# A change to a kernel

A Trainium2 kernel in Tile. Each change is traced through the code before it is run; then its result is given, and at the end why.

## The reference

~~~python
import numpy as np
import jax
import jax.numpy as jnp
def _softmax(x, axis=-1):
    return jax.nn.softmax(x, axis=axis)
def _gelu(x):
    return jax.nn.gelu(x, approximate=True)
def _silu(x):
    return jax.nn.silu(x)
def _sigmoid(x):
    return jax.nn.sigmoid(x)
def _layernorm(x, axis=-1, eps=1e-5):
    m = jnp.mean(x, axis=axis, keepdims=True)
    v = jnp.var(x, axis=axis, keepdims=True)
    return (x - m) / jnp.sqrt(v + eps)
def _scatter_add(tgt, idx, src, axis=0):
    return tgt.at[idx].add(src)
def _segment_sum(src, seg, n):
    return jax.ops.segment_sum(src, seg, n)
kernel_name = 'mk_rec_standalone_d1_rec_5d73a8'
def setup_inputs(seed: int = 0):
    np.random.seed(seed)
    _w = jnp.asarray
    def _rec_inputs():
        import jax
        import jax.numpy as jnp
        _rk = jax.random.key(seed)
        r_feat = -0.000292821 + 1.00034 * jax.random.normal(jax.random.fold_in(_rk, 1), (16384, 256), jnp.float32)
        r_bids = jax.random.randint(jax.random.fold_in(_rk, 2), (16384,), 0, 8, jnp.int32)
        return r_feat, r_bids
    r_feat, r_bids = _rec_inputs()
    def _L0_rec_setup():
        import jax, jax.numpy as jnp
        import numpy as np
        B = 8
        LMAX = 3072
        IN_DIM = 256
        RED = 8
        EPS = 1e-05
        NEG = -1000000000.0
        key = jax.random.key(seed)
        ks = jax.random.split(key, 8)
        N = 16384
        d = IN_DIM
        dqk = d // RED
        feat = jax.random.normal(ks[0], (N, d), jnp.float32)
        bids = jnp.sort(jax.random.randint(ks[1], (N,), 0, B)).astype(jnp.int32)
        s = 1.0 / np.sqrt(d)
        Wq = jax.random.normal(ks[2], (d, dqk), jnp.float32) * s
        Wk = jax.random.normal(ks[3], (d, dqk), jnp.float32) * s
        Wv = jax.random.normal(ks[4], (d, d), jnp.float32) * s
        Wt = jax.random.normal(ks[5], (d, d), jnp.float32) * s
        gamma = jnp.ones((d,), jnp.float32)
        beta = jnp.zeros((d,), jnp.float32)
        return {'feat': feat, 'bids': bids, 'Wq': Wq, 'Wk': Wk, 'Wv': Wv, 'Wt': Wt, 'gamma': gamma, 'beta': beta}
    _L0_rec_all = _L0_rec_setup()
    _L0_rec_in = {k: v for k, v in _L0_rec_all.items() if k in ('Wq', 'Wk', 'Wv', 'Wt', 'gamma', 'beta', )}
    del _L0_rec_all
    return {
        "r_feat": r_feat,
        "r_bids": r_bids,
        "L0_rec_Wq": _L0_rec_in["Wq"],
        "L0_rec_Wk": _L0_rec_in["Wk"],
        "L0_rec_Wv": _L0_rec_in["Wv"],
        "L0_rec_Wt": _L0_rec_in["Wt"],
        "L0_rec_gamma": _L0_rec_in["gamma"],
        "L0_rec_beta": _L0_rec_in["beta"],
    }
def reference(r_feat, r_bids, L0_rec_Wq, L0_rec_Wk, L0_rec_Wv, L0_rec_Wt, L0_rec_gamma, L0_rec_beta):
    import jax
    import jax.numpy as jnp
    def _L0_rec_ref(feat, bids, Wq, Wk, Wv, Wt, gamma, beta):
        import jax, jax.numpy as jnp
        import numpy as np
        B = 8
        LMAX = 3072
        IN_DIM = 256
        RED = 8
        EPS = 1e-05
        NEG = -1000000000.0
        N, d = feat.shape
        q = feat @ Wq
        k = feat @ Wk
        v = feat @ Wv
        starts = jnp.searchsorted(bids, jnp.arange(B, dtype=bids.dtype))
        pos = jnp.arange(N, dtype=bids.dtype) - starts[bids]
        def pad(x):
            return jnp.zeros((B, LMAX, x.shape[-1]), x.dtype).at[bids, pos].set(x)
        qp, kp, vp = (pad(q), pad(k), pad(v))
        mask = jnp.zeros((B, LMAX), bool).at[bids, pos].set(True)
        scores = jnp.einsum('bld,bmd->blm', qp, kp)
        scores = jnp.where(mask[:, None, :], scores, NEG)
        attn = jax.nn.softmax(scores, axis=-1)
        rp = jnp.einsum('blm,bmd->bld', attn, vp)
        r = rp[bids, pos]
        t = r @ Wt
        mu = t.mean(axis=0)
        var = t.var(axis=0)
        tn = (t - mu) / jnp.sqrt(var + EPS) * gamma + beta
        return feat + jax.nn.relu(tn)
    y = _L0_rec_ref(r_feat, r_bids, L0_rec_Wq, L0_rec_Wk, L0_rec_Wv, L0_rec_Wt, L0_rec_gamma, L0_rec_beta)
    return y
~~~

## The kernel

This version passes the check below. Parts that the changes do not touch are left out, as marked.

~~~python
from contextlib import ExitStack
import concourse.bass as bass
import concourse.tile as tile
from concourse import mybir
from concourse.bass import ds, ts
from concourse.masks import make_identity
from concourse._compat import with_exitstack
F32 = mybir.dt.float32
I32 = mybir.dt.int32
BF16 = mybir.dt.bfloat16
F16 = mybir.dt.float16
F8 = mybir.dt.float8e4
# ... lines 13 to 17 left out
P = 128
NB = 8
# ... lines 20 to 22 left out
CH = 512
CT = CH // P
CAP = (LMAX // CH + 1) * CH
FT = 6
FW = FT * P
# ... lines 28 to 43 left out
):
    nc = tc.nc
    N, D = feat.shape
    DQ = wq.shape[1]
    J = N // P
    DH = D // P
    assert J == P and N == P * J and DH == 2 and DQ == 32
    const = ctx.enter_context(tc.tile_pool(name="const", bufs=1))
# ... lines 52 to 56 left out
    ident = const.tile([P, P], F32, name="ident")
# ... lines 58 to 64 left out
    eps_t = const.tile([P, 1], F32, name="eps_t")
    nc.vector.memset(eps_t, EPS)
    ridx = const.tile([P, J], I32, name="ridx")
    with ExitStack() as att:
        keep = att.enter_context(tc.tile_pool(name="keep", bufs=1))
# ... lines 70 to 74 left out
        wvt = keep.tile([P, DH, D], F32, name="wvt")
        with ExitStack() as prep:
            pp = prep.enter_context(tc.tile_pool(name="prep", bufs=1))
# ... lines 78 to 104 left out
            irow = pp.tile([P, P], F32, name="irow")
# ... lines 106 to 113 left out
            shift = pp.tile([P, P], F32, name="shift")
# ... lines 115 to 156 left out
            sel = pp.tile([NB, P], F32, name="sel")
# ... lines 158 to 190 left out
            def tmp(name):
                return pp.tile([P, J], F32, name=name)
# ... lines 193 to 227 left out
            gbase = pp.tile([P, NB], F32, name="gbase")
# ... lines 229 to 253 left out
            edge = pp.tile([P, 2, NB], F32, name="edge")
            for side, (a, c) in enumerate(((0, -LMAX), (LMAX - 1, -1))):
                at, at2 = tmp(f"at{side}"), tmp(f"at2{side}")
# ... lines 257 to 268 left out
            zrow = pp.tile([P, NB], F32, name="zrow")
# ... lines 270 to 284 left out
        seg = att.enter_context(tc.tile_pool(name="seg", bufs=1))
        work = att.enter_context(tc.tile_pool(name="work", bufs=2))
# ... lines 287 to 291 left out
        acc = seg.tile([P, CT, D], F32, name="acc")
        den = seg.tile([P, CT], F32, name="den")
        nmax = seg.tile([P, CT], F32, name="nmax")
        for b in range(NB):
# ... lines 296 to 315 left out
            with tc.tile_pool(name=f"psA{b}", bufs=2, space=PSUM) as psA:
                with tc.For_i(0, n_chunks) as c:
# ... lines 318 to 326 left out
                    xT = work.tile([P, DH, CH], F32, tag="xT", name=f"xT{b}")
# ... lines 328 to 401 left out
    GT = 8
    fin = ctx.enter_context(tc.tile_pool(name="fin", bufs=1))
    io = ctx.enter_context(tc.tile_pool(name="io", bufs=3))
    psF = ctx.enter_context(tc.tile_pool(name="psF", bufs=1, space=PSUM))
    tt = [fin.tile([P, GT, D], F32, name=f"tt{g}") for g in range(J // GT)]
    stat = {k: fin.tile([P, D], F32, name=k) for k in ("mean", "scale")}
# ... lines 408 to 419 left out
    ps_m = psF.tile([P, 2, D], F32, name="ps_m")
# ... lines 421 to 434 left out
    for g in range(J // GT):
        nc.vector.tensor_tensor(tt[g], tt[g], over_tokens(stat["mean"]), ALU.subtract)
        sq = io.tile([P, GT, D], F32, tag="y", name=f"sq{g}")
# ... lines 438 to 442 left out
    nc.vector.tensor_mul(stat["scale"], stat["scale"], gamma_bc)
# ... lines 444 to 449 left out
        nc.vector.tensor_tensor(y, tt[g], over_tokens(stat["scale"]), ALU.mult)
# ... lines 451 to 453 left out
ENGINES = ("PE", "ACT", "DVE", "POOL", "SP")
RINGS = {"POOL": 48, "SP": 40, "ACT": 16}
class Op:
    __slots__ = (
        "n", "eng", "emit", "dma", "when", "seq", "waits", "needed", "bit", "val",
        "know", "slot", "loose", "carrier", "quiet",
    )
class Program:
    def __init__(self, nc):
# ... lines 463 to 473 left out
        self.loose, self.done = nc.alloc_semaphore("of_rows"), nc.alloc_semaphore("groups_done")
# ... lines 475 to 504 left out
        o.eng, o.emit, o.dma, o.when = eng, emit, dma, self.when
# ... lines 506 to 605 left out
    def values_of_waits(self):
# ... lines 607 to 627 left out
        done, at = set(), {e: 0 for e in ENGINES}
        moved = True
        while moved:
            moved = False
            for e, ops in order.items():
                while at[e] < len(ops) and all(d.carrier in done for d in ops[at[e]].waits):
# ... lines 634 to 636 left out
        for e, ops in order.items():
            assert at[e] == len(ops), (e, at[e], len(ops), [(d.eng, d.n) for d in ops[at[e]].waits])
        return order
    def run(self):
# ... lines 641 to 662 left out
        def stream(eng):
            ops = order[eng]
            def go(e):
                k = 0
                while k < len(ops):
# ... lines 668 to 672 left out
                    end = k
# ... lines 674 to 689 left out
        self.pg, self.when = pg, when
    def __enter__(self):
        self.old, self.pg.when = self.pg.when, self.when
    def __exit__(self, *_):
        self.pg.when = self.old
class Fast(Program):
    def given(self, e, k):
        return _Given(self, (e, k))
    def mm(self, out, lhsT, rhs, start=True, stop=True):
        return self.op(
            "PE", lambda e: e.matmul(out, lhsT, rhs, start=start, stop=stop, skip_group_check=True),
            [lhsT, rhs], [out],
        )
    def tr(self, out, in_, ident):
        return self.op("PE", lambda e: e.transpose(out, in_, ident), [in_, ident], [out])
    def act(self, out, in_, func, bias=0.0, scale=1.0):
        more = [x for x in (bias, scale) if not isinstance(x, (int, float))]
        return self.op(
            "ACT", lambda e: e.activation(out, in_, func, bias=bias, scale=scale), [in_, *more], [out]
        )
    def copy(self, eng, out, in_):
        if eng == "ACT":
            return self.op("ACT", lambda e: e.copy(out, in_), [in_], [out])
        return self.op(eng, lambda e: e.tensor_copy(out, in_), [in_], [out])
    def tt(self, out, a, b, op, eng="DVE"):
        return self.op(eng, lambda e: e.tensor_tensor(out, a, b, op), [a, b], [out])
    def ts(self, out, a, s1, op0, s2=None, op1=ALU.bypass, accum=None, eng="DVE"):
        more = [x for x in (s1, s2) if x is not None and not isinstance(x, (int, float))]
        outs = [out] if accum is None else [out, accum]
        return self.op(
            eng,
            lambda e: e.tensor_scalar(
                out, a, s1, s2, op0, op1, accum_out=accum, **({"saturate": False} if out.dtype == F8 else {})
            )
            if accum is not None
            else e.tensor_scalar(out, a, s1, s2, op0, op1),
            [a, *more], outs,
        )
    def stt(self, out, a, s, b, op0, op1, accum=None):
        more = [s] if not isinstance(s, (int, float)) else []
        outs = [out] if accum is None else [out, accum]
        return self.op(
            "DVE",
            lambda e: e.scalar_tensor_tensor(out, a, s, b, op0, op1, accum_out=accum)
            if accum is not None
            else e.scalar_tensor_tensor(out, a, s, b, op0, op1),
            [a, b, *more], outs,
        )
    def red(self, out, in_, op=ALU.add):
        return self.op("DVE", lambda e: e.tensor_reduce(out, in_, AX.X, op), [in_], [out])
    def scan(self, out, a, b):
        return self.op(
            "DVE", lambda e: e.tensor_tensor_scan(out, a, b, 0.0, ALU.mult, ALU.add), [a, b], [out]
        )
    def recip(self, out, in_):
        return self.op("DVE", lambda e: e.reciprocal(out, in_), [in_], [out])
    def tr32(self, out, in_):
        return self.op("DVE", lambda e: e.transpose(out, in_), [in_], [out])
    def set(self, eng, out, value):
        return self.op(eng, lambda e: e.memset(out, value), [], [out])
# ... lines 750 to 757 left out
    def dma(self, queue, out, in_, after=()):
        return self.op(queue, lambda e: e.dma_start(out, in_), [in_], [out], dma=True, after=after)
# ... lines 760 to 777 left out
def fast_path(nc, feat, bids, wq, wk, wv, wt, gamma, beta, out, bad):
    N, D = feat.shape
    DQ = wq.shape[1]
    J = N // P
    DH = D // P
    assert J == P and N == P * J and DH == 2 and DQ == 32
    GT = 8
    NG = J // GT
    NL = NB + 1
    TT = NB * FT
    TS = TT - 2
    EDGE = (NB - 2) * FW + 4 * P
    QA, QB = 4 * P, 2 * P
    pg = Fast(nc)
# ... lines 792 to 794 left out
    end = start
    plan = []
    def at(name, shape, dtype, off):
        h = nc.alloc_sbuf_tensor_at(name, shape, dtype, offset=off)
        pg.place(h, "SB", off, mybir.dt.size(dtype))
        return h
    def new(name, shape, dtype=F32):
        nonlocal end
        size = mybir.dt.size(dtype)
        for d in shape[1:]:
            size *= d
        plan.append((name, shape, dtype, end))
        h = at(name, shape, dtype, end)
        end += size + -size % 32
        return h
    def many(name, n, w=1):
        return cut(new(name, [P, n * w]), *[w] * n)
    def cut(h, *widths):
        ends = [sum(widths[: i + 1]) for i in range(len(widths))]
        return [h[:, x - w : x] for x, w in zip(ends, widths)]
    def addr(h):
        return pg.where[h.name][1]
    def slot_of(e, u):
        return e * FT + u - (2 if e else 0)
    def tiles_of(e):
        return FT if e else 4
    rooms = [new(f"room{i}", [P, GT, D]) for i in range(5)]
    xs = new("xs", [P, TS, D])
    hot = new("hot", [P, NG // 2, GT, P], F8)
    SQ = 4
    tk = new("tk", [P, TS + SQ, D])
    sq = [tk[:, TS + i, :] for i in range(SQ)]
    vs, k = [None] * 2, [None] * 2
    at_end = addr(tk) + TS * D * 4
    pb = new("pb", [P, FT, QB])
    vs[1] = new("vs1", [P, FT, D + 1])
    at_scores = end
# ... lines 832 to 841 stand in the diff
    it16 = new("it16", [P, FT * P], F16)
    irow, jc, turn_of = new("irow", [P, P]), new("jc", [P, FT]), new("turn_of", [1, NG])
# ... lines 844 to 875 stand in the diff
    cnt7, ew = new("cnt7", [P, 2, 2]), new("ew", [P, 2, FT])
    hc, s7 = new("hc", [P, NG // 2]), new("s7", [P, 2, 2])
    mask, idx = new("mask", [P, TT]), new("idx", [P, TT + LT], I32)
    reads_r, rdens = new("reads_r", [P, TT]), new("rdens", [P, TT])
    rid_f, one_b = new("rid_f", [P, 2, LT]), new("one_b", [P, 1], BF16)
# ... lines 881 to 889 stand in the diff
    we = new("we", [P, P])
    tmp_at = addr(tk) + (3 * FT - 4) * D * 4
    tmp_end = addr(tk) + TS * D * 4
    def tmp(name, shape, dtype=F32):
        nonlocal tmp_at
        size = mybir.dt.size(dtype)
        for d in shape[1:]:
            size *= d
        h = at(name, shape, dtype, tmp_at)
        tmp_at += size + -size % 32
        assert tmp_at <= tmp_end
        return h
    wv_sb, wt_sb, wvT = tmp("wv_sb", [P, DH, D]), tmp("wt_sb", [P, DH, D]), tmp("wvT", [P, DH, D])
    zt = tmp("zt", [P, D])
    b_i, bs_i = (tmp(x, [P, J], I32) for x in ("b_i", "bs_i"))
    tri, onesb, sm, sa, sc_ = (
        tmp("tri", [P, P], BF16), tmp("onesb", [P, P], BF16), tmp("sm", [P, P]), tmp("sa", [P, P]),
        tmp("sc", [P, P]),
    )
    dif, shf = tmp("dif", [P, P], BF16), tmp("shf", [P, P], BF16)
    bs_f, own0, own1, neg = (tmp(x, [P, J]) for x in ("bs_f", "own0", "own1", "neg"))
    nwi, wfl = tmp("nwi", [P, 2], I32), tmp("wfl", [P, 2])
# ... lines 912 to 918 stand in the diff
    b_f, tok, same, own = (tmp(x, [P, J]) for x in ("b_f", "tok", "same", "own"))
    lose, row = (tmp(x, [P, J]) for x in ("lose", "row"))
    pci = tmp("pci", [P, 1], I32)
    st_bc, st_lo, st_hi = (tmp(x, [P, NB]) for x in ("st_bc", "st_lo", "st_hi"))
    at1, at2 = tmp("at1", [P, J]), tmp("at2", [P, J])
    at_h = tmp("at_h", [P, J], BF16)
    pos, below, above = tmp("pos", [P, J]), tmp("below", [P, J]), tmp("above", [P, J])
    row_i = tmp("row_i", [P, J], I32)
    g16, gcmp = tmp("g16", [1, NG]), tmp("gcmp", [1, NB, NG])
    gcmp2 = at("gcmp2", [1, NB, NG], F32, addr(row))
    from_, past = tmp("from_", [1, 10]), tmp("past", [1, 10])
    tcmp, tcmp2 = tmp("tcmp", [1, 10, NG]), tmp("tcmp2", [1, 10, NG])
    grp, parts_i = tmp("grp", [1, NB]), tmp("parts_i", [P, 1], I32)
    assert end >= at_lists + 8192
    room.enter_context(nc.sbuf_tensor("arena", [P, (end - start + 31) // 4], F32))
# ... lines 934 to 938 left out
    ps_s, ps_o, ps_m = bank[0:4], bank[4:6], bank[6:8]
    turn = [0]
    def nb():
        turn[0] += 1
        return ps_m[turn[0] % 2]
    ORDER = (0, 1, 2, 3, 4, 5, 6, 15, 14, 13, 12, 7, 8, 9, 10, 11)
    t_rows = nc.dram_tensor("t_rows", [NB * FW, D], F32, kind="Internal").ap()
    row_of = nc.dram_tensor("row_of", [N, 1], I32, kind="Internal").ap()
    edge_of = nc.dram_tensor("edge_of", [N], BF16, kind="Internal").ap()
    def over_j(x, n=NB):
        return x.unsqueeze(2).to_broadcast([P, n, J])
    def over_e(x, n=NB):
        return x.unsqueeze(1).to_broadcast([P, n, J])
# ... lines 952 to 955 left out
    pg.dma("SP", b_i[:], bids2)
    pg.dma("SP", w4[:, :, 0:DQ], wq.rearrange("(h p) m -> p h m", p=P))
    pg.dma("SP", w4[:, :, 3 * DQ : 4 * DQ], wk.rearrange("(h p) m -> p h m", p=P))
    pg.dma("ACT", wv_sb[:], wv.rearrange("(h p) m -> p h m", p=P))
    pg.dma("ACT", wt_sb[:], wt.rearrange("(h p) m -> p h m", p=P))
    pg.iota(irow[:], [[1, P]], 0)
    pg.iota(pcol[:], [[0, 1]], 1)
    pg.set("POOL", zt[:], 0.0)
    pg.iota(pci[:], [[0, 1]], 1)
    pg.iota(ecol[:], [[1, NB]], 0)
    pg.iota(it16[:], [[1, FT * P]], 0)
    pg.iota(rcol[:], [[P, FT]], 1)
    pg.iota(tok[:], [[1, J]], J)
    pg.set("DVE", ones[:], 1.0)
    pg.set("DVE", onesb[:], 1.0)
    pg.set("DVE", one_b[:], 1.0)
    pg.set("DVE", bs_i[96:P, :], -1)
    pg.ts(tri[:], irow[:], pcol[:], ALU.is_gt)
    pg.ts(pm[:], pcol[:], float(PS), ALU.is_lt)
    pg.ts(shf[:], irow[:], pcol[:], ALU.subtract, 1.0, ALU.is_equal)
    pg.stt(dif[:], irow[:], pcol[:], shf[:], ALU.is_equal, ALU.subtract)
    pg.ts(dl[:, :, J : J + 1], pcol[:].unsqueeze(1).to_broadcast([P, 2, 1]), 0.0, ALU.is_gt, float(J), ALU.mult)
    pg.ts(nwi[:, 0:1], pci[:], -1, ALU.mult)
    pg.tt(nwi[:, 0:1], nwi[:, 0:1], pci[:], ALU.bitwise_and)
    pg.copy("DVE", wfl[:, 0:1], nwi[:, 0:1])
    pg.tt(wfl[:, 1:2], pcol[:], wfl[:, 0:1], ALU.subtract)
# ... lines 982 to 984 left out
    def blank(h):
        for b in bank[h]:
            pg.copy(
                "ACT", b[:].rearrange("p (n c) -> p n c", n=4), ones[:].unsqueeze(1).to_broadcast([P, 4, P])
            )
    def zero_rows(e):
        n = tiles_of(e)
        pg.copy(
            "ACT", xs[:, slot_of(e, 0) : slot_of(e, 0) + n, :], zt[:].unsqueeze(1).to_broadcast([P, n, D])
        )
    zero_rows(0)
    blank(slice(4, 6))
    pg.dma("SP", bs_i[0 : P - PS, :], bids2[PS:P, :])
    pg.set("POOL", reads_r[:], 0.0)
# ... lines 999 to 1012 stand in the diff
        n = hi - lo
        ps = ps or nb()
        last = lm[:, lo:hi, J - 1 : J].rearrange("p e x -> p (e x)")
        pg.mm(ps[:, 0:n], tri[:], last)
        pg.mm(ps[:, n : 2 * n], onesb[:], last)
        def first():
            pg.copy("DVE", cbeg[:, lo:hi], ps[:, 0:n])
        def then():
            pg.copy("DVE", n_bc[:, lo:hi], ps[:, n : 2 * n])
            pg.ts(n_1[:, lo:hi], ps[:, n : 2 * n], 1.0, ALU.max)
        def last_():
            up = min(hi, NB)
            pg.ts(armf[:, lo:up], n_bc[0:1, lo:up], 4.0 * P, ALU.is_ge)
            pg.stt(tiles_i[:, lo:up], n_bc[0:1, lo:up], 5.0 * P, armf[:, lo:up], ALU.is_ge, ALU.add)
        return first, then, last_
    def spread(e, ps=None, eng="ACT"):
        b = (ps or nb())[:, QB : QB + J]
        pg.mm(b, dif[:], lm[:, e, :], start=True, stop=False)
        pg.mm(b, shf[:], lm[:, e, J - 1 : J].to_broadcast([P, J]), start=False, stop=True)
        pg.copy(eng, dl[:, e % 2, 0:J], b)
    def list_tests(e, T, part=None):
# ... lines 1034 to 1037 left out
        if e < NB:
            at_ = e * FT
            pg.ts(mask[:, at_ : at_ + T], rcol[:, 0:T], n_1[:, e : e + 1], ALU.is_ge, NEG, ALU.mult)
            pg.ts(reads_r[:, at_ : at_ + T], rcol[:, 0:T], n_bc[:, e : e + 1], ALU.is_lt)
    came = {}
    def list_half(e, h, ps):
# ... lines 1044 to 1046 left out
        for t in range(n):
            c = 3 * h + t
            pg.mm(pc[:, t, :], ge[:, e % 2, c * P : (c + 1) * P], dl[:, e % 2, 0 : J + 1])
        def finish():
            for t in range(n):
                c = 3 * h + t
                pg.ts(
                    junk[t % 2][:], pc[:, t, 0:J], rcol[:, c : c + 1], ALU.is_le, None, ALU.add,
# ... lines 1055 to 1060 left out
            for t in range(3 * h, 3 * h + n):
                if e < NB:
                    came[e] = pg.gather(
                        xs[:, slot_of(e, t), :], feat, idx[:, at_ + t : at_ + t + 1], N, track=False
                    )
        return finish
    def present(e, t):
        return ExitStack() if t < 4 else pg.given(e, t - 4)
# ... lines 1069 to 1246 left out
    pg.copy("DVE", st_bc[:], sB[:, 0:NB])
    pg.ts(st_lo[:], st_bc[:], -float(LMAX), ALU.add)
    pg.ts(st_hi[:], st_bc[:], float(LMAX), ALU.add)
    pg.ts(rc[:], n_bc[:, 0:1], float(P), ALU.min, 1.0, ALU.max)
    pg.recip(rc[:], rc[:])
    def owners(e):
        pg.ts(own1[:], b_f[:], float(e), ALU.is_equal)
        pg.stt(own1[:], tok[:], st_lo[:, e : e + 1], own1[:], ALU.is_ge, ALU.mult)
        pg.stt(own1[:], tok[:], st_hi[:, e : e + 1], own1[:], ALU.is_lt, ALU.mult)
        pg.stt(lose[:], tok[:], st_bc[:, e : e + 1], same[:], ALU.is_lt, ALU.mult)
        pg.tt(lose[:], lose[:], own1[:], ALU.mult)
        pg.tt(own1[:], own1[:], lose[:], ALU.subtract)
        pg.scan(lm[:, e, 0:J], ones[:], own1[:])
    bx = [bank[0], bank[1]]
    def turned(t):
        for h in range(DH):
            pg.tr(bx[h][:, t * P : (t + 1) * P], xs[:, t, h * P : (h + 1) * P], ident[:])
# ... lines 1264 to 1266 left out
    pg.ts(negx[:], xsum[:], rc[:], ALU.mult, -1.0, ALU.mult)
    wv_wt(0)
    turned(1)
    for h in range(DH):
        pg.mm(sA[:, 0:1], w4[:, h, :], negx[:, h : h + 1], start=(h == 0), stop=(h == 1))
# ... lines 1272 to 1281 left out
    pg.ts(cqk[:], sA[:, 0:1], -1.0, ALU.mult)
# ... lines 1283 to 1289 left out
    h1()
    last_()
    for e in range(2, NB):
        pg.dma(
            "SP", xs[:, slot_of(e, 0) : slot_of(e, 0) + FT, :], zt[:].unsqueeze(1).to_broadcast([P, FT, D]),
            [came[1]],
        )
    pg.dma(
# ... lines 1298 to 1303 stand in the diff
    pg.set("POOL", ridl[:], NB * FW)
    pg.set("POOL", crow[:], 30000)
    for i, g in enumerate(ORDER):
        pg.set("POOL", turn_of[:, g : g + 1], float(i + 1))
    values(0, 0)
    scores(0, 0, range(4))
    values(0, 1)
# ... lines 1311 to 1317 stand in the diff
            if work:
                work.pop(0)()
    def everyone():
        def a():
            pg.tt(m3[:], over_e(b_f[:]), over_j(ecol[:]), ALU.is_equal)
        def b():
            pg.tt(w3[:], m3[:], over_j(st_bc[:]), ALU.mult)
        def c():
            by_token(pos[:], w3[:])
            pg.tt(pos[:], tok[:], pos[:], ALU.subtract)
        def d():
# ... lines 1329 to 1331 left out
            pg.tt(lose[:], neg[:], below[:], ALU.subtract)
# ... lines 1333 to 1345 left out
    def numbers():
        T2 = 4 + FT
        def by_e(x):
            return x.unsqueeze(2).to_broadcast([1, NB, NG])
        def by_g(x):
            return x.unsqueeze(1).to_broadcast([1, NB, NG])
        def by_t(x):
            return x.unsqueeze(2).to_broadcast([1, T2, NG])
        def all_g(x):
            return x.unsqueeze(1).to_broadcast([1, T2, NG])
        def a():
            pg.ts(g16[:], irow[0:1, 0:NG], float(GT * P), ALU.mult)
            pg.tt(gcmp[:], by_e(st_hi[0:1, :]), by_g(g16[:]), ALU.is_gt)
            pg.ts(g16[:], g16[:], float(GT * P), ALU.add)
# ... lines 1360 to 1363 left out
        def c():
            pg.set("DVE", past[:], float(N))
            pg.copy("DVE", from_[:, 0:4], idx[0:1, 0:4])
            pg.copy("DVE", from_[:, 4:10], idx[0:1, FT : 2 * FT])
            pg.copy("DVE", past[:, 0:3], idx[0:1, 1:4])
            pg.copy("DVE", past[:, 4:9], idx[0:1, FT + 1 : 2 * FT])
        def d():
            pg.tt(tcmp[:], all_g(g16[:]), by_t(from_[:]), ALU.is_gt)
            pg.ts(past[:], past[:], float(GT * P), ALU.add)
            pg.tt(tcmp2[:], by_t(past[:]), all_g(g16[:]), ALU.is_ge)
        def f():
            pg.tt(tcmp[:], tcmp[:], tcmp2[:], ALU.mult)
            for lo, hi in ((0, 4), (4, T2)):
                pg.tt(
                    tcmp[:, lo:hi, :], tcmp[:, lo:hi, :],
                    gcmp[:, lo // 4 : lo // 4 + 1, :].to_broadcast([1, hi - lo, NG]), ALU.mult,
# ... lines 1380 to 1389 left out
        def i():
            pg.copy("DVE", armf[:, 1:NB], tiles_i[:, 1:NB])
# ... lines 1392 to 1394 left out
        def j():
            pg.ts(over[:, 0:1], n_bc[:, 0:1], 4.0 * P, ALU.is_ge)
            pg.ts(over[:, 1:NB], n_bc[:, 1:NB], float(FW), ALU.is_ge)
            pg.ts(over[:, NB:NL], n_bc[:, NB:NL], float(LW), ALU.is_ge)
        return [a, b, c, d, f, g, h, i, j]
    def tables():
        def a():
            pg.ts(frow[:], ecol[:], float(FW), ALU.mult)
            pg.stt(gbase[:], frow[:], 1.0, cbeg[:, 0:NB], ALU.subtract, ALU.add)
            pg.tt(w3[:], lm[:, 0:NB, 0:J], over_j(gbase[:]), ALU.add)
        def b():
            pg.tt(w3[:], w3[:], o3[:], ALU.mult)
        def c():
            by_token(row[:], w3[:])
            pg.ts(at1[:], own[:], 30000.0, ALU.mult)
            pg.tt(row_i[:], row[:], at1[:], ALU.add)
            pg.dma("SP", row_of.rearrange("(p j) x -> p (j x)", j=J), row_i[:])
# ... lines 1412 to 1420 stand in the diff
            pg.stt(off[:], parts_i[:], -float(LMAX) / (2 * NB), off[:], ALU.mult, ALU.add)
            pg.stt(
                pick[:, 0:NB], irow[:, 0:NB], e8[:], st_bc[:], ALU.is_equal, ALU.mult, accum=first_p[:]
            )
            pg.tt(off[:], off[:], first_p[:], ALU.add)
            pg.ts(first_p[:], off[:], 0.0, ALU.is_lt, 4.0 * N, ALU.mult)
            pg.tt(cidx[:], off[0:32, :], first_p[0:32, :], ALU.add)
            pg.ts(eof[:, 0:1], e8[:], float(FW), ALU.mult)
            pg.ts(eof[:, 1:2], e8[:], float(FW), ALU.mult, float(FW), ALU.add)
            pg.ts(parts_i[:], pci[:], 2 * NB - 1, ALU.bitwise_and)
            pg.copy("DVE", emod[:], parts_i[:])
            pg.ts(parts_i[:], pci[:], 6 * NB, ALU.bitwise_and)
            pg.ts(later[:, 0:1], parts_i[:], float(2 * NB), ALU.is_ge)
            pg.ts(later[:, 1:2], parts_i[:], float(4 * NB), ALU.is_ge)
            pg.ts(ehot[:], parts_i[:], float(6 * NB), ALU.is_ge, 99.0, ALU.mult)
            pg.tt(ehot[:], ehot[:], emod[:], ALU.add)
            pg.gather(crow[:], row_of, cidx[:], N)
        def g():
            pg.ts(cown[:], crow[:], eof[0:32, 0:1], ALU.is_ge)
            pg.stt(cown[:], crow[:], eof[0:32, 1:2], cown[:], ALU.is_lt, ALU.mult)
            pg.stt(cown[:], crow[:], 1.0, cown[:], ALU.add, ALU.mult)
            pg.ts(cdiag[:], irow[0:32, 0 : 2 * NB], emod[0:32, :], ALU.is_equal, cown[:], ALU.mult)
            ps = nb()
            pg.mm(ps[:, 0 : 2 * NB], ones[0:32, :], cdiag[:])
            e_ps = ps[:, 0 : 2 * NB].rearrange("p (s e) -> p s e", s=2)
            pg.ts(edge[:], e_ps, 0.0, ALU.is_equal)
            pg.stt(zrow[:], frow[:], 1.0, n_bc[:, 0:NB], ALU.add, ALU.add)
            for side in range(2):
                pg.tt(edge[:, side, :], edge[:, side, :], zrow[:], ALU.mult)
            pg.tt(edge[:], edge[:], e_ps, ALU.add)
            pg.stt(
                pick[:], irow[:, 0 : 2 * NB], emod[:], edge[:].rearrange("p s e -> p (s e)"),
                ALU.is_equal, ALU.mult, accum=ecf[:],
            )
            pg.ts(zrow[:, 0:1], ecf[:], float(EDGE), ALU.is_gt, float(N), ALU.mult)
            pg.stt(eidx[:], ecf[:], 1.0, zrow[:, 0:1], ALU.subtract, ALU.add)
        def counts():
            pg.red(wc[:], hc[:])
            pg.ts(first_p[:], later[:, 0:1], -1.0, ALU.mult, 1.0, ALU.add)
            pg.ts(we[:], ones_n[:], wc[:], ALU.mult, first_p[:], ALU.mult)
            for side in range(2):
                for i in range(2):
                    pg.ts(s7[:, side, i : i + 1], emod[:], float(side * NB + NB - 1 - i), ALU.is_equal)
            ps = nb()
            pg.mm(ps[:, 0:4], we[:], s7[:].rearrange("p s i -> p (s i)"))
            pg.ts(cnt7[:].rearrange("p s i -> p (s i)"), ps[:, 0:4], float(N), ALU.mult)
            for i in (1, 0):
                e, lo = NB - 1 - i, 4 * i
                pg.ts(e7[:], edge[:, :, e], float(e * FW + 1), ALU.subtract)
                for side in range(2):
                    pg.ts(
                        ew[:, side, lo:FT], rcol[:, lo:FT], e7[:, side : side + 1], ALU.is_equal,
                        cnt7[:, side, i : i + 1], ALU.mult,
                    )
                weights = reads_r[:, e * FT + lo : (e + 1) * FT]
                for side in range(2):
                    pg.tt(weights, weights, ew[:, side, lo:FT], ALU.add)
        def h():
            pg.ts(at1[:], b_f[:], 99.0, ALU.subtract)
            pg.tt(at2[:], at1[:], below[:], ALU.mult)
            pg.stt(at1[:], at1[:], float(NB), above[:], ALU.add, ALU.mult)
            pg.stt(
                at_h[:].rearrange("p (i b) -> p b i", i=GT), at2[:].rearrange("p (b i) -> p b i", i=GT), 99.0,
                at1[:].rearrange("p (b i) -> p b i", i=GT), ALU.add, ALU.add,
# ... lines 1485 to 1498 stand in the diff
        for t in range(LT):
            pg.gather(ridl[:, t : t + 1], row_of, idxo[:, t : t + 1], N)
        for t in range(LT):
            pg.gather(xl[:, t, :], feat, idx[:, TT + t : TT + t + 1], N, track=False)
    ps_d = [ps_o[t % 2][:, 384 + t * 2 * FT : 384 + (t + 1) * 2 * FT] for t in range(LT)]
    def doubles(t):
        if t == 0:
            for i in range(2):
                pg.ts(rid_f[:, i, :], ridl[:], -float((NB - 2 + i) * FW), ALU.add)
        for i in range(2):
            pg.ts(ge[:, i, :], it16[:], rid_f[:, i, t : t + 1], ALU.is_equal)
    def doubled(t):
        for m in range(2 * FT):
            pg.mm(ps_d[t][:, m : m + 1], ge[:, m // FT, m % FT * P : (m % FT + 1) * P], one_b[:])
    def weigh():
        last_two = reads_r[:, (NB - 2) * FT : TT]
        for t in range(LT):
            pg.tt(last_two, last_two, ps_d[t], ALU.add)
    def one_hot():
        C = NG // 2
        def part(c):
            def go():
                x = eb[c % 2]
                for r in range(2):
                    pg.dma(
                        "SP", x[64 * r : 64 * r + 64, :],
                        edge_of[ORDER[2 * c + r] * GT * P : (ORDER[2 * c + r] + 1) * GT * P].unsqueeze(0).to_broadcast(
                            [64, GT * P]
                        ),
                    )
            def end():
                pg.ts(
                    hot[:, c, :, :].rearrange("e i (a b) -> e i a b", a=GT),
                    eb[c % 2][:].rearrange("e (a i b) -> e i a b", a=GT, i=GT), ehot[:], ALU.is_equal,
                    None, ALU.add, accum=hc[:, c : c + 1],
                )
            return go, end
# ... lines 1536 to 1542 left out
    feat3 = feat.rearrange("(g p i) d -> g p i d", p=P, i=GT)
    out3 = out.rearrange("(g p i) d -> g p i d", p=P, i=GT)
    def group_in(i, after=()):
        pg.dma("SP", fb[i % NF][:], feat3[ORDER[i]], after)
    def repeated(t):
        pg.act(rsq[:], tl[:, t, :], AF.Square)
        pg.tt(acc[:, 0, :], acc[:, 0, :], tl[:, t, :], ALU.add)
# ... lines 1550 to 1563 left out
    for e in range(NB - 1):
# ... lines 1565 to 1574 left out
        for u in range(FT):
# ... lines 1576 to 1618 left out
            if u == 0:
                if ahead < NB:
                    second()
                if e == NB - 2:
                    for t in range(LT):
                        pg.gather(tl[:, t, :], t_rows[0 : (NB - 2) * FW, :], ridl[:, t : t + 1], (NB - 2) * FW)
                    group_in(5)
# ... lines 1626 to 1629 left out
                xt_rest(n)
                project(n, 0)
                if e:
                    scores(e, 1, None)
            if u == 3:
                project(n, 1)
                pg.set("DVE", spot2[:], 0.0)
                scores(n, 0, range(4))
# ... lines 1638 to 1643 stand in the diff
            ready = []
            if e > 2 and beside:
                beside.pop(0)()
            if u < tiles_of(e):
                lag.append((e, u))
            for _ in range(0 if e == 0 else 2 if u % 2 else 1):
                if lag:
                    square(*lag[0])
                    ready.append(lag.pop(0))
            if e == 0 and u in (1, 5):
                pg.copy("ACT", spot[:], ones[:, 0:1])
            if (e, u) in EARLY:
                group_in(EARLY.index((e, u)))
            if e == NB - 2 and u == 4:
                pg.gather(ecat[:, 0, :], t_rows[0:EDGE, :], eidx[:], EDGE)
# ... lines 1659 to 1662 left out
            if e == 4 and u == 3:
                pg.set("POOL", tk[:, TS - 2 : TS, :], 0.0)
            if e == 5 and u == 3:
                pg.register("POOL", "writes", writes[:], 16 * (6 * NB + LT), 16 * (4 * NB + LT - 1))
                pg.register("POOL", "lastg", lastg[:], NG, 1)
                pg.register("POOL", "third", third_l[:], 1)
                for e_ in range(NB):
                    pg.register("POOL", ("g", e_), upto[0:1, e_ : e_ + 1], NG, 1)
                    for t_ in range(4 if e_ < 2 else 0):
                        x = 4 * e_ + t_
                        pg.register("POOL", ("t", e_, t_), upto_t[0:1, x : x + 1], NG, 1)
                    if e_:
# ... lines 1675 to 1690 stand in the diff
            moments(*ready.pop())
        attended(e, u)
        if u == 0:
            repeated_too()
        if u == 1:
            scores(e, 1, None)
        for x in ready:
# ... lines 1698 to 1710 stand in the diff
    group_in(9)
    for u in (4, 5):
# ... lines 1713 to 1737 stand in the diff
            pg.mm(unit_banks[n][:], ident[:], unit(*first_units[n]), start=True, stop=False)
    first_in(0, 2)
    blocks = []
    for e_ in range(NB):
        for lo in (0, 2, 4)[0 : 3 if e_ else 2]:
            m = slot_of(e_, lo)
            blocks.append((e_, lo, tk[:, m : m + 2, :], xs[:, m : m + 2, :]))
    for lo, hi in ((0, 2), (2, LT)):
        blocks.append((0, 0, tl[:, lo:hi, :], xl[:, lo:hi, :]))
    turned_rows = [at(f"turned_rows{i}", [P, DH, 2, P], F32, addr(eb[i])) for i in range(2)]
    def forth(n):
        e, lo, y, _ = blocks[n]
        into, w = bank[4 + n % 2], y.shape[1]
        for t in range(w):
            with present(e, lo + t):
                for h in range(DH):
                    at0 = (h * 2 + t) * P
                    pg.tr(into[:, at0 : at0 + P], y[:, t, h * P : (h + 1) * P], ident[:])
    def cut_off(n):
        e, lo, y, _ = blocks[n]
        into, w = bank[4 + n % 2], y.shape[1]
        with present(e, lo):
            for h in range(DH):
                pg.act(
                    turned_rows[n % 2][:, h, 0:w, :],
                    into[:, h * 2 * P : (h * 2 + w) * P].rearrange("p (t c) -> p t c", t=w), AF.Relu,
                    bias=of_channel[:, DH + h : DH + h + 1], scale=of_channel[:, h : h + 1],
                )
            free = pg.when is None
        if not free:
            pg.copy("ACT", spot[:], ones[:, 0:1])
    def back(n):
        e, lo, y, x = blocks[n]
        into, w = bank[6], y.shape[1]
        for t in range(w):
            with present(e, lo + t):
                for h in range(DH):
                    at0 = (t * 2 + h) * P
                    pg.tr(into[:, at0 : at0 + P], turned_rows[n % 2][:, h, t, :], ident[:])
    def joined(n):
        e, lo, y, x = blocks[n]
        into, w = bank[6], y.shape[1]
        with present(e, lo):
            pg.tt(y, x, into[:, 0 : w * D].rearrange("p (t d) -> p t d", t=w), ALU.add)
# ... lines 1782 to 1822 stand in the diff
    done = pg.done
    def finish(w):
        pg.op("SP", lambda e: e.sem_inc(done, 1), [], [], after=[w])
    stores, counted = [], 0
    all_units = [(i, x) for i in range(NG) for x in range(0, GT, 2)]
    AHEAD = 4
    def by_scalar(i, x):
        return x in ((2, 6) if i == 0 else (6,))
    def produce(n):
# ... lines 1832 to 1835 left out
        begun = (i, x) in first_units
        if by_scalar(i, x) and not begun:
            pg.mm(pf[:], ident[:], unit(i, x), start=True, stop=False)
        for u in range(2):
            pg.mm(
                pf[:, u * D : (u + 1) * D], hot[:, i // 2, x + u, :], y3[:, i % 2, :],
# ... lines 1842 to 1852 left out
    for c in range(NG // 2):
        for r in range(2):
            i = 2 * c + r
            for s_, step in enumerate(steps_of(i)):
                n, x = i * (GT // 2) + s_, 2 * s_
# ... lines 1858 to 1866 left out
                if by_scalar(i, x):
                    pg.copy("ACT", unit(i, x), pf[:])
                elif (i, x) in first_units:
                    pg.copy("DVE", unit(i, x), pf[:])
# ... lines 1871 to 1892 left out
    def stored(key):
        pg.op("POOL", lambda x: (x.wait_ge(done, 1), x.wait_ge(done, pg.regs[("POOL", key)])), [], [])
# ... lines 1895 to 1909 left out
    pg.op("POOL", lambda x: (x.wait_ge(done, 1), x.wait_ge(done, pg.regs[("POOL", "lastg")])), [], [])
# ... lines 1911 to 1919 left out
    nc.gpsimd.wait_ge(pg.loose, pg.regs[("POOL", "writes")])
# ... lines 1921 to 1967 left out
~~~

## The check

Each version is built for the chip and then run in the instruction-level simulator with its race detector on. The run must end, and the outputs must be finite and agree with the reference within bounds. A version can fail by a data race, a semaphore race, a deadlock, NaN or inf, wrong values, a read of memory that it has not written, or a refusal by the build. The simulator fills memory that was never written with NaN and refuses most reads of bytes that still belong to an earlier tile. Tile gives a tile its slot at its first write; tiles of one tag take their slots in the order in which the code first writes them, while other ready work may be reordered; a deadlock over slots is found when the kernel is built. The race detector takes semaphore waits and drains, with what follows from them, as order. Queue order serves between TensorE's matmuls and transposes, except in the row-tile case below; on another engine it does not order a compute instruction's write after an earlier compute instruction's read, whatever the distance. It also counts as data races, when nothing orders them, two engines on one PSUM bank and 32-partition quadrant, reads included; two matmuls from different row tiles of one tiling mode into one bank and quadrant; and two Pool instructions in which different Q7 cores both read or both write the same 16 partitions, the cores being counted from each operand's start partition. A wait on an engine's compute instruction covers its earlier compute instructions. Most reads of SBUF or PSUM bytes last written under another tensor's name are refused, padding included.

## Change 1, to the kernel above

~~~diff
--- before.py
+++ after.py
@@ -832,10 +832,10 @@
     q, k[1] = new("q", [P, FT * P]), new("k1", [P, 2, P])
     pa = new("pa", [P, 4, FT, P])
     at_values = end
-    k[0] = new("k0", [P, 2, P])
-    w4, wvt = new("w4", [P, DH, P]), new("wvt", [P, DH, D])
-    xT = new("xT", [P, DH, FT * P])
     vs[0] = new("vs0", [P, FT, D + 1])
+    k[0], w4 = new("k0", [P, 2, P]), new("w4", [P, DH, P])
+    at_turned = end
+    wvt, xT = new("wvt", [P, DH, D]), new("xT", [P, DH, FT * P])
     at_lists = end
     lm, dl = new("lm", [P, NL, J], BF16), new("dl", [P, 2, J + 2], BF16)
     ge = new("ge", [P, 2, FT * P], BF16)
@@ -844,32 +844,31 @@
     crow, cown, cidx = new("crow", [32, 1], I32), new("cown", [32, 1]), new("cidx", [32, 1], I32)
     cdiag = new("cdiag", [32, 2 * NB])
     free_at = [addr(x) for x in rooms] + [at_lists]
-    for x in (at_values, at_scores):
-        free_at += [x, x + 8192]
-    free_at += [at_end + 8192, at_end]
+    free_at += [at_values, at_turned, at_scores, at_scores + 8192, at_end + 8192, at_end]
+    assert at_turned >= at_values + 8192 and at_lists >= at_turned + 8192
     NF = len(free_at)
     fb = [at(f"f{i}", [P, GT, D], F32, x) for i, x in enumerate(free_at)]
     ident, ones = new("ident", [P, P]), new("ones", [P, P])
     ones_n = new("ones_n", [P, P])
     acc = new("acc", [P, 2, D])
-    by_reads = new("by_reads", [P, 3, P])
-    junk = [at(f"junk{i}", [P, P], F32, addr(by_reads) + i * P * 4) for i in range(2)]
+    junk2 = new("junk2", [P, 2, P])
+    junk = [at(f"junk{i}", [P, P], F32, addr(junk2) + i * P * 4) for i in range(2)]
+    E2 = 2 * NB
+    yT = at("yT", [P, DH, 2, 4, E2], BF16, addr(junk2))
+    ident_b = new("ident_b", [P, P], BF16)
     ecat = new("ecat", [P, 2, D])
     xl, tl = new("xl", [P, LT, D]), new("tl", [P, LT, D])
     eb = [new("eb0", [P, GT * P], BF16), new("eb1", [P, GT * P], BF16)]
-    sel = at("sel", [P, FT, P], F32, addr(eb[0]))
-    sel6 = at("sel6", [P, 2, P], F32, addr(eb[0]) + FT * P * 4)
-    st_t = at("st_t", [P, 2 * D], F32, addr(eb[0]))
-    ss = at("ss", [P, 2 * D], F32, addr(eb[1]))
-    yh = at("yh", [P, D], BF16, addr(by_reads))
+    sel = at("sel", [P, FT, E2], F32, addr(eb[0]))
+    sel6 = at("sel6", [P, 2, E2], F32, addr(eb[0]) + FT * E2 * 4)
     y3 = at("y3", [P, 2, D], BF16, addr(acc))
-    ye = at("ye", [P, D], F32, addr(acc) + 1024)
     pcol, pm, emod, ehot, wc, e8, off, first_p = many("cols", 8)
-    cqk, rc, eps_t, spot, spot2, odd, ecf, by_quarter, of_channel = cut(
-        new("more_cols", [P, 15]), 1, 1, 1, 1, 1, 1, 1, 4, 4
+    cqk, rc, eps_t, spot, spot2, odd, ecf, by_reads, of_channel, gb, sums_of, v4 = cut(
+        new("more_cols", [P, 26]), 1, 1, 1, 1, 1, 1, 1, 3, 4, 4, 4, 4
     )
+    ye = new("ye", [P, DH, E2])
     cbeg, n_bc, n_1, over, cnt_f = many("by_list", 5, NL)
-    v8, s8, zrow, gbase, frow = many("by_segment", 5, NB)
+    zrow, gbase, frow = many("by_segment", 3, NB)
     ecol, rcol = new("ecol", [P, NB]), new("rcol", [P, FT])
     later, e7, eof, xsum, negx = many("pairs", 5, 2)
     rsq = at("rsq", [P, D], F32, addr(ecat) + 1024)
@@ -881,9 +880,6 @@
     eidx, ridl, idxo = cut(new("places", [P, 1 + 2 * LT], I32), 1, LT, LT)
     armf = new("armf", [1, NB])
     upto, tiles_i, writes, lastg, third_l, upto_t = cut(new("numbers", [1, 2 * NB + 13], I32), NB, NB, 1, 1, 1, 10)
-    gb = new("gb", [P, 2, 32])
-    gt_, bt_ = gb[:, 0, 0:NB], gb[:, 1, 0:NB]
-    ss8 = new("ss8", [P, 2, NB])
     good = at("good", [P, TT], F32, addr(mask))
     edge = new("edge", [P, 2, NB])
     pick = new("pick", [P, 2 * NB])
@@ -912,7 +908,6 @@
     less, hit1, hit2, popc, stv, lowp = (
         tmp(x, [P, NB]) for x in ("less", "hit1", "hit2", "popc", "stv", "lowp")
     )
-    graw = tmp("graw", [P, 2, 32])
     o3 = tmp("o3", [P, NB, J], BF16)
     m3, w3 = tmp("m3", [P, NB, J], BF16), tmp("w3", [P, NB, J])
     own_b = tmp("own_b", [P, J], BF16)
@@ -999,14 +994,9 @@
     pg.set("POOL", eps_t[:], EPS)
     pg.set("POOL", ones_n[:], 1.0 / N)
     pg.set("POOL", rdens[:], 1.0)
-    pg.set("POOL", graw[:], 0.0)
     pg.set("POOL", acc[:], 0.0)
     for i in range(2):
         pg.set("POOL", vs[i][:, :, D : D + 1], 1.0)
-    for i in range(4):
-        s = slice(32 * i, 32 * i + NB)
-        pg.dma("SP", graw[s, 0, :], gamma.rearrange("(c i) -> c i", i=32))
-        pg.dma("SP", graw[s, 1, :], beta.rearrange("(c i) -> c i", i=32))
     def cast_bids():
         pg.copy("DVE", b_f[:], b_i[:])
     def prefix(lo, hi, ps=None):
@@ -1298,6 +1288,9 @@
         "SP", t_rows[4 * P : FW, :].rearrange("(t p) d -> p t d", p=P),
         zt[:].unsqueeze(1).to_broadcast([P, FT - 4, D]),
     )
+    for i, x in enumerate((gamma, beta)):
+        for h in range(DH):
+            pg.dma("SP", gb[:, DH * i + h : DH * i + h + 1], x[h * P : (h + 1) * P].unsqueeze(1))
     for x in (xl, tl, ecat):
         n = x.shape[1]
         pg.dma("SP", x[:], zt[:].unsqueeze(1).to_broadcast([P, n, D]))
@@ -1311,7 +1304,6 @@
     mark(ps_o[0])
     pg.copy("ACT", spot[:], ones[:, 0:1])
     owners(2)
-    pg.tr32(gb[:].rearrange("p s i -> p (s i)"), graw[:].rearrange("p s i -> p (s i)"))
     work = []
     def slot(n=1):
         for _ in range(n):
@@ -1412,9 +1404,6 @@
         def near():
             pg.ts(parts_i[:], pci[:], NB - 1, ALU.bitwise_and)
             pg.copy("DVE", e8[:], parts_i[:])
-            pg.ts(parts_i[:], pci[:], 5, ALU.arith_shift_right)
-            pg.copy("DVE", first_p[:], parts_i[:])
-            pg.ts(by_quarter[:], irow[:, 0:4], first_p[:], ALU.is_equal)
             pg.ts(parts_i[:], pci[:], NB, ALU.bitwise_and)
             pg.ts(off[:], parts_i[:], (LMAX - 1) / NB, ALU.mult)
             pg.ts(parts_i[:], pci[:], 2 * NB, ALU.bitwise_and)
@@ -1485,14 +1474,13 @@
             )
             pg.dma("SP", edge_of.rearrange("(p j) -> p j", j=J), at_h[:])
         def i():
-            ed = edge[:].rearrange("p s e -> p (s e)").unsqueeze(1).to_broadcast([P, NB, 2 * NB])
+            ed = edge[:].rearrange("p s e -> p (s e)")
             for e in (NB - 1, NB - 2):
                 for u in range(0 if e == NB - 1 else 4, FT):
                     x = sel[:, u, :] if e == NB - 1 else sel6[:, u - 4, :]
-                    pg.ts(
-                        x.rearrange("p (r c) -> p r c", r=NB), ed, float(e * FW + 1), ALU.subtract,
-                        rcol[:, u : u + 1], ALU.is_equal,
-                    )
+                    pg.ts(x, ed, float(e * FW + 1), ALU.subtract, rcol[:, u : u + 1], ALU.is_equal)
+            pg.copy("ACT", ident_b[:], ident[:])
+            pg.set("POOL", yT[:], 0.0)
         return [a, b, c, near, h, g], i, counts
     def others():
         pg.ts(idxo[:], idx[:, TT : TT + LT], float(LMAX), ALU.add)
@@ -1638,6 +1626,8 @@
             if u == 4:
                 scores(n, 0, range(4, 6))
             if u == 5:
+                if e == NB - 2:
+                    group_in(6)
                 values(n, 2)
             for x in ready:
                 moments(*x)
@@ -1675,16 +1665,24 @@
                         pg.register("POOL", e_, tiles_i[0:1, e_ : e_ + 1], 2)
     slot(99)
     e = NB - 1
-    b_e, sums = ps_m
+    b_e, sums = ps_m[0][:, 0 : DH * E2], ps_m[1][:, 0 : 2 * DH]
     for x in lag:
         square(*x)
         ready.append(x)
-    def choose_rows(u):
-        with present(e, u):
-            pg.mm(b_e[:, 0:D], sel[:, u, :], tk[:, slot_of(e, u), :], start=(u == 0), stop=False)
-    def choose_ahead(u):
-        with present(e - 1, u):
-            pg.mm(b_e[:, 0:D], sel6[:, u - 4, :], tk[:, slot_of(e - 1, u), :], start=False, stop=False)
+    def chosen(rows, which, start=False, stop=False):
+        for h in range(DH):
+            pg.mm(b_e[:, h * E2 : (h + 1) * E2], rows[:, h * P : (h + 1) * P], which, start=start, stop=stop)
+    def choose_rows(u, stop=False):
+        chosen(tk[:, slot_of(e, u), :], sel[:, u, :], stop=stop)
+    def summed(rows, s, weights, start=False, stop=False):
+        for h in range(DH):
+            pg.mm(
+                sums[:, DH * s + h : DH * s + h + 1], rows[:, h * P : (h + 1) * P], weights, start=start, stop=stop
+            )
+    def sum_rows(u, stop=False):
+        weights = by_reads[:, u - 3 : u - 2]
+        summed(tk[:, slot_of(e, u), :], 0, weights, stop=stop)
+        summed(sq[(e * FT + u) % SQ], 1, weights, stop=stop)
     for u in range(4):
         attend(e, u)
         if u == 3:
@@ -1698,13 +1696,10 @@
             moments(*x)
         ready = [(e, u)]
         if u == 1:
-            for t in range(3, FT):
-                m = e * FT + t
-                pg.ts(by_reads[:, t - 3, :], ones_n[:], reads_r[:, m : m + 1], ALU.mult)
+            pg.tt(by_reads[:], reads_r[:, e * FT + 3 : (e + 1) * FT], ones_n[:, 0:3], ALU.mult)
         if u == 2:
             pg.act(ecat[:, 1, :], ecat[:, 0, :], AF.Square)
         if u == 0:
-            group_in(6)
             group_in(7)
         if u == 1:
             group_in(8)
@@ -1713,25 +1708,26 @@
         attend(e, u)
         mark(ps_s[3])
         attended(e, u)
-    pg.mm(sums[:], we[:], ecat[:].rearrange("p s d -> p (s d)"), start=True, stop=False)
-    for u in (4, 5):
-        m = e * FT + u
-        with present(e, u):
-            pg.mm(sums[:, 0:D], by_reads[:, u - 3, :], tk[:, slot_of(e, u), :], start=False, stop=False)
-            pg.mm(sums[:, D : 2 * D], by_reads[:, u - 3, :], sq[m % SQ], start=False, stop=False)
-    pg.mm(sums[:], ones_n[:], acc[:].rearrange("p s d -> p (s d)"), start=False, stop=False)
-    m = e * FT + 3
-    pg.mm(sums[:, 0:D], by_reads[:, 0, :], tk[:, slot_of(e, 3), :], start=False, stop=False)
-    pg.mm(sums[:, D : 2 * D], by_reads[:, 0, :], sq[m % SQ], start=False, stop=True)
-    for u in range(4):
+    group_in(10)
+    for s_ in range(2):
+        summed(ecat[:, s_, :], s_, we[:, 0:1], start=True)
+    chosen(ecat[:, 0, :], ident[:, 0:E2], start=True)
+    for u in range(3):
         choose_rows(u)
     for u in (4, 5):
-        choose_rows(u)
-        choose_ahead(u)
-    pg.mm(b_e[:, 0:D], ident[:], ecat[:, 0, :], start=False, stop=True)
+        with present(e - 1, u):
+            chosen(tk[:, slot_of(e - 1, u), :], sel6[:, u - 4, :])
+    for s_ in range(2):
+        summed(acc[:, s_, :], s_, ones_n[:, 0:1])
+    for u in (4, 5):
+        with present(e, u):
+            sum_rows(u)
+            choose_rows(u)
+    sum_rows(3, True)
+    choose_rows(3, True)
     def unit(i, x):
         return fb[i % NF][:, x : x + 2, :].rearrange("p t d -> p (t d)")
-    first_units = [(i, x) for i in range(2) for x in range(0, GT, 2)][0:5]
+    first_units = [(i, x) for i in range(2) for x in range(0, GT, 2)][0:3]
     unit_banks = bank[0:4] + bank[7:8]
     def first_in(lo, hi):
         for n in range(lo, hi):
@@ -1782,41 +1778,33 @@
     pg.set("POOL", y3[:], 0.0)
     forth(0)
     forth(1)
-    first_in(2, 4)
-    group_in(10)
     group_in(11)
-    pg.tr32(st_t[:], sums[:])
-    first_in(4, 5)
-    mq = st_t[:].rearrange("p (s c i) -> p s c i", s=2, i=32)[:, :, :, 0:1].rearrange("p s c i -> p s (c i)")
-    pg.tt(v8[:], mq[:, 0, :], mq[:, 0, :], ALU.mult)
-    pg.tt(v8[:], mq[:, 1, :], v8[:], ALU.subtract)
-    pg.ts(v8[:], v8[:], 0.0, ALU.max)
-    pg.act(s8[:], v8[:], AF.Sqrt, bias=eps_t[:])
-    pg.recip(s8[:], s8[:])
-    pg.tt(ss8[:, 0, :], s8[:], gt_, ALU.mult)
-    pg.tt(v8[:], mq[:, 0, :], ss8[:, 0, :], ALU.mult)
-    pg.tt(ss8[:, 1, :], bt_, v8[:], ALU.subtract)
-    pg.tr32(
-        ss[:].rearrange("p (c i) -> p c i", i=32),
-        ss8[:].rearrange("p s e -> p (s e)").unsqueeze(2).to_broadcast([P, 2 * NB, 32]),
-    )
-    scale, shift = ss[:, 0:D], ss[:, D : 2 * D]
-    four = pick[:].rearrange("p (c k) -> p c k", k=4)
-    pg.tt(
-        four, ss8[:].rearrange("p s (h k) -> p (s h) k", k=4), by_quarter[:].unsqueeze(1).to_broadcast([P, 4, 4]),
-        ALU.mult, "POOL",
-    )
-    pg.tt(four[:, :, 0:2], four[:, :, 0:2], four[:, :, 2:4], ALU.add, "POOL")
-    pg.tt(of_channel[:].unsqueeze(2), four[:, :, 0:1], four[:, :, 1:2], ALU.add, "POOL")
+    mean, var, scale, shift = sums_of[:, 0:DH], v4[:, 0:DH], of_channel[:, 0:DH], of_channel[:, DH : 2 * DH]
+    pg.copy("DVE", sums_of[:], sums)
+    pg.tt(var, mean, mean, ALU.mult)
+    pg.tt(var, sums_of[:, DH : 2 * DH], var, ALU.subtract)
+    pg.ts(var, var, 0.0, ALU.max)
+    pg.act(v4[:, DH : 2 * DH], var, AF.Sqrt, bias=eps_t[:])
+    pg.recip(v4[:, DH : 2 * DH], v4[:, DH : 2 * DH])
+    pg.tt(scale, v4[:, DH : 2 * DH], gb[:, 0:DH], ALU.mult)
+    pg.tt(var, mean, scale, ALU.mult)
+    pg.tt(shift, gb[:, DH : 2 * DH], var, ALU.subtract)
+    for h in range(DH):
+        pg.ts(
+            ye[:, h, :], b_e[:, h * E2 : (h + 1) * E2], scale[:, h : h + 1], ALU.mult, shift[:, h : h + 1], ALU.add
+        )
+    twice = ye[:].unsqueeze(2).to_broadcast([P, DH, 2, E2])
+    pg.ts(yT[:, :, :, 0, :], twice, 0.0, ALU.max)
+    pg.stt(ye[:], ye[:], 0.0, yT[:, :, 0, 0, :], ALU.max, ALU.subtract)
+    pg.copy("DVE", yT[:, :, :, 1, :], twice)
+    pg.tt(yT[:, :, :, 2, :], twice, yT[:, :, :, 1, :], ALU.subtract)
     cut_off(0)
-    pg.tt(ye[:], b_e[:, 0:D], scale, ALU.mult)
-    pg.tt(ye[:], ye[:], shift, ALU.add)
-    pg.ts(yh[:], ye[:], 0.0, ALU.max, later[:, 0:1], ALU.mult)
-    pg.stt(ye[:], ye[:], 0.0, yh[:], ALU.max, ALU.subtract)
-    pg.ts(yh[:], ye[:], later[:, 1:2], ALU.mult)
-    for r in range(2):
-        h = slice(64 * r, 64 * r + 64)
-        pg.tt(y3[h, r, :], ye[h, :], yh[h, :], ALU.subtract)
+    y_rows = ps_m[0][:, D : 2 * D]
+    for h in range(DH):
+        pg.mm(y_rows[:, h * P : (h + 1) * P], yT[:, h, :, :, :].rearrange("p d k r -> p (d k r)"), ident_b[:])
+    first_in(2, 3)
+    pg.copy("ACT", y3[0:64, 0, :], y_rows[0:64, :])
+    pg.copy("DVE", y3[64:P, 1, :], y_rows[64:P, :])
     cut_off(1)
     for t in range(LT):
         pg.gather(tl[:, t, :], t_rows, ridl[:, t : t + 1], NB * FW)
~~~

### Trace

1. The hunks, in order.
 - Layout: `vs0`, `k0`, `w4`, then `at_turned`, `wvt`, `xT`. `free_at` gets `at_turned`; `by_reads` becomes three columns; new `junk2`, `yT`, `ident_b`, `sums_of`, `v4`; `ye` and `gb` get another shape and place; `sel`/`sel6` shrink to 16 columns.
 - Removed: `graw`, its DMAs, `gt_`, `bt_`, `ss8`, `v8`, `s8`, `by_quarter`, `tr32`. Added: four SP DMAs into `gb`.
 - `i()`: `sel` narrow, `ident_b` copied, `yT` zeroed.
 - `group_in(6)` and `group_in(10)` move earlier.
 - `chosen`, `summed`, `sum_rows` replace the wide matmuls into banks 6 and 7.
 - `first_units` falls from 5 to 3.
 - The tail computes scale and shift per channel, and `y3` through `yT` and a matmul into `ps_m[0][:, D : 2 * D]`.

2. Layout in bytes per partition. `vs0` is 6*257*4 = 6168, padded to 6176; `k0` and `w4` are 1024 each, so `at_turned` = `at_values` + 8224. `wvt` 2048 + `xT` 6144 = 8192, so `at_lists` = `at_turned` + 8192. Both new asserts hold. `free_at` has 5 + 1 + 6 = 12 entries as before. The `more_cols` widths are 7*1 + 3 + 4*4 = 26, matching `[P, 26]`.

3. Does the earlier `group_in(6)` overwrite live data? It fills `fb[6]`, over `vs[0]`, `k[0]` and most of `w4`, at e = 6, u = 5. The following `values(n, 2)` has n = 7 and so would fill `vs[1]`. `project(n, 1)`, the last apparent use of `w4`, stands at u = 3. The call of `attend(6, 5)` is in omitted lines; in the printed loop for e = 7, `attend` opens each trip. Nothing printed reads `vs[0]` after the load.

4. `group_in(7)` covers exactly `wvt` and `xT`, at e = 7, u = 0, after `values(7, 2)`. `group_in(10)` covers the last 2048 bytes of `pb` and 6144 of `vs1`, after the loop `for u in (4, 5)` with its `attend`. `group_in(11)`, over `sq`, still follows `sum_rows`. These close, since each load follows the last printed reader in program order, and `Program` derives its waits from the operands.

5. Overlays. `sel` (384) and `sel6` (128) lie inside `eb[0]` (2048). `turned_rows` is written by `cut_off`, after the last `choose_rows`. `yT` is 2*2*4*16*2 = 512 bytes, exactly over `junk[0]`. Could a later write to `junk[0]` spoil the zeros of digit 3? The call of `i()` is in omitted lines, so this stays open and carries no weight.

6. `gb`: each `x[h * P : (h + 1) * P].unsqueeze(1)` is [128, 1] and lands in column `DH * i + h`; columns 0-1 are gamma and 2-3 beta. The readers use `gb[:, 0:DH]` and `gb[:, DH : 2 * DH]`. Written before read, under one name.

7. Edge accumulation in bank 6. `b_e` is `ps_m[0][:, 0:32]`. Its first call is `chosen(ecat[:, 0, :], ident[:, 0:E2], start=True)`, whose loop issues two matmuls, both with `start=start`:
 - h = 0: columns 0-15, start. The bank's bits are cleared, ecat data is written, bits of 0-15 are set.
 - h = 1: columns 16-31, start, all 128 partitions again. What happens to the bits of columns 0-15? The Trainium skill (PSUM) states that a first matmul clears the bits, not the data, over the whole 2 KiB bank on the quadrants written. So bits 0-15 go clear; 16-31 are set.

 Next is `choose_rows(0)`, start False. For h = 0 the bits are clear, so the product overwrites the ecat rows and sets the bits. For h = 1 it adds. Trips u = 1, 2, the conditional ones and u = 3 all add to what is left. At the end channels 128-255 hold the full sum, while channels 0-127 have lost the whole `ecat` term.

8. Does the old code show the same form? It had `start=(u == 0)` on a single 256-wide matmul, and one 512-wide `pg.mm(sums[:], we[:], ..., start=True, stop=False)`. One start per bank each time, so nothing was cleared between groups.

9. Sums in bank 7. `sums` is `ps_m[1][:, 0:4]`. The loop `for s_ in range(2): summed(ecat[:, s_, :], s_, we[:, 0:1], start=True)` issues four starts, into columns 0, 1, 2, 3. After column 0: bits {0}; after 1: {1}; after 2: {2}; after 3: {3}. Then `summed(acc[:, s_, :], s_, ones_n[:, 0:1])` runs without start: columns 0, 1 and 2 are overwritten by the `acc` term, and column 3 adds. If the run conditions are false, the same four matmuls still run, as none of them is inside `present`.
 The mean of both channel halves and the mean square of half 0 thus lack the `ecat` term; the mean square of half 1 keeps it.

10. Could the lost term be zero or negligible? `we` is `ones_n` times `wc`, and `wc` sums `hc`, the number of tokens matched to each edge row by `hot`. `r_bids` is random and unsorted, so `pos = n - starts[bids]` lies below -`LMAX` or past `LMAX` for most of the 16384 tokens, and the clamped gather sends those to edge rows. The edge rows therefore carry most of the weight. Dropping it changes mean and variance grossly and leaves half 1 with a mean square that does not match its mean. In half 0 the edge rows taken from `ecat` are zero in `b_e`, so `ye` there is just the shift. Every output row takes scale and shift from these values.
 The result is finite: `pg.ts(var, var, 0.0, ALU.max)` clamps and `eps_t` is added, so no NaN arises.

11. Remaining places. `y_rows` has lhsT [128, (2*4*16) = 128] in bf16 and `ident_b` in bf16; its two starts are single matmuls, not accumulations, so clearing bits costs nothing. Rows (d, k, r) match `emod` (16 values), and digit 3 takes the zeros of `yT`. ACT reads partitions 0-63 and DVE 64-127 of bank 6, which are different quadrants. `first_in(2, 3)` uses bank 2, and (0, 6), no longer begun, gets its own start in `produce`. The [P, 1] scalars and the broadcasts of `ye` are legal VectorE operands. These close.

12. Weighing. The repeated start in steps 7 and 9 holds on every schedule, because TensorE completes matmuls in program order and no branch skips them. The accumulated values are finite and all written, and no race or hang is shown. The open points (call of `i()`, place of `attend(6, 5)`) are possibilities only. The forecast is finite wrong values, from the lost `ecat` terms in banks 6 and 7.

Verdict before the run: it gives wrong values (chance of passing: 9 in 100).

### Result

The version gave wrong values.

~~~text
output 0 (16384, 256): relative error 2.183e-01 (under 2e-2 is asked for); farthest at (947, 88): 8.668238639831543 for 5.350371360778809
~~~

## Trying a fix

Steps 7 and 9 found it: repeated starts in banks 6 and 7 discard `ecat` terms, likely giving relative error 2.183e-01 and 8.668 for 5.350 at (947, 88), a half-0 channel. Each bank needs one start, on its first matmul; later columns then overwrite where bits are clear.

~~~diff
--- before.py
+++ after.py
@@ -1672,5 +1672,7 @@
     def chosen(rows, which, start=False, stop=False):
         for h in range(DH):
-            pg.mm(b_e[:, h * E2 : (h + 1) * E2], rows[:, h * P : (h + 1) * P], which, start=start, stop=stop)
+            pg.mm(
+                b_e[:, h * E2 : (h + 1) * E2], rows[:, h * P : (h + 1) * P], which, start=start and h == 0, stop=stop
+            )
     def choose_rows(u, stop=False):
         chosen(tk[:, slot_of(e, u), :], sel[:, u, :], stop=stop)
@@ -1678,5 +1680,6 @@
         for h in range(DH):
             pg.mm(
-                sums[:, DH * s + h : DH * s + h + 1], rows[:, h * P : (h + 1) * P], weights, start=start, stop=stop
+                sums[:, DH * s + h : DH * s + h + 1], rows[:, h * P : (h + 1) * P], weights,
+                start=start and s + h == 0, stop=stop
             )
     def sum_rows(u, stop=False):
~~~

Each bank's bits are now cleared once, by the matmul into its first column group. The remaining `ecat` matmuls meet clear bits and overwrite; all later terms add. No instruction, operand or byte count changes, so no new race or space risk arises. The bank-6 starts for `y_rows` come after `b_e` is read. The remaining risk is a second value fault in the digits of `yT`, or in a left-out line, that the large error hid. Chance of passing: 89 in 100.

The patched version passed the check.

The pass confirms that the repeated starts were the fault, and it shows no second one in `yT` or in the left-out lines. It does not test the two hunks apart, and the patched version was not run on a chip. The patch cures the fault: the `ecat` terms stay in the sums. It gives up no overlap and no part of the change, and the printed lines show no other place to mend.

## Why change 1 failed

The rule is the Trainium skill's PSUM page: a matmul with `first_mm` clears the written-bits, not the data, over its whole 2 KiB bank on the quadrants it writes, and a later matmul without it overwrites where the bit is clear. That `start=True` sets this flag is an inference that the runs fit.

Before the change, one start stood at the head of each bank's wide accumulation. A chip would lose the same terms by that page, measured on trn2; not run there.

The trace in hindsight. The first forecast, of finite wrong values, was right. Steps 7 and 9 decided it, and step 8 rightly found one start per bank in the old code.

Step 10 is false in "`we` is `ones_n` times `wc`": `counts()` also multiplies by `first_p`, which is 1 minus `later[:, 0:1]`, so rows with `later` set weigh zero. Step 1 lists `tr32` as removed; its printed calls are, but no hunk touches its definition in `Fast`.

The layout sums of steps 2, 4 and 5 recount correctly. Step 3's place of `attend(6, 5)` and step 5's call of `i()` rested on left-out lines. The patched version passes and its patch alters neither the loads nor the overlays, so those two doubts are settled for the check.

To carry over. When one wide accumulating matmul is split into several column pieces of one PSUM bank, count the starts per bank and quadrant: no start of another piece may come between a piece's first matmul and the last one that adds to it. Where the pieces are open at the same time, only the first matmul issued there carries a start; pieces that are completed one after another may each have their own.
